# A change to a kernel

A Trainium2 kernel in raw Bass. Each change is traced through the code before it is run; then its result is given, and at the end why.

## The inputs

From the reference program:

~~~python
kernel_name = 'mk_xattn_ffn_d2_seqx_r8_b441b2'
~~~

The reference program's inputs, by name, type and shape:

~~~text
x: float32 [16, 64, 512]
ctx_4096: float32 [16, 64, 512]
pos_BxS2: int32 [16, 64]
mask_BxSxS2_ik0: int32 [16, 64, 64]
L0_xattn_Wq: float32 [512, 4096]
L0_xattn_Wk: float32 [512, 1024]
L0_xattn_Wv: float32 [512, 1024]
L0_xattn_Wo: float32 [4096, 512]
L0_ffn_w_gate: float32 [256, 512]
L0_ffn_s_wgate: float32 [256]
L0_ffn_w_up: float32 [256, 512]
L0_ffn_s_wup: float32 [256]
L0_ffn_w_down: float32 [512, 256]
L0_ffn_s_wdown: float32 [512]
L0_ffn_inv_gate: float32 [512]
L0_ffn_inv_up: float32 [512]
L0_ffn_inv_inter: float32 [256]
L1_xattn_Wq: float32 [1536, 512]
L1_xattn_Wk: float32 [384, 512]
L1_xattn_Wv: float32 [384, 512]
L1_xattn_Wo: float32 [512, 1536]
L1_ffn_gate: float32 [8, 16]
L1_ffn_kernel: float32 [512, 512]
L1_ffn_bias: float32 [512]
L1_ffn_lora_A: float32 [16, 32, 512]
L1_ffn_lora_B: float32 [16, 512, 32]
L1_ffn_lora_A_shared: float32 [32, 512]
L1_ffn_lora_B_shared: float32 [512, 32]
~~~

## The kernel

This version passes the check below. Parts that the changes do not touch are left out, as marked.

~~~python
from contextlib import ExitStack
import concourse.bass as bass
from concourse import mybir
P = 128
F32 = mybir.dt.float32
F32R = mybir.dt.float32r
BF16 = mybir.dt.bfloat16
I32 = mybir.dt.int32
U8 = mybir.dt.uint8
ALU = mybir.AluOpType
ACT = mybir.ActivationFunctionType
AX = mybir.AxisListType.X
B, S, E = 16, 64, 512
TOK = B * S
NT = TOK // P
KE = E // P
# ... lines 17 to 26 left out
class Layer:
    def __init__(self, name, groups, dim, pieces, chunks, offsets, split_slots):
        self.name, self.groups, self.dim, self.pieces, self.chunks = name, groups, dim, pieces, chunks
# ... lines 30 to 53 left out
        self.nj, self.nqk, self.nv = len(self.jobs), done, v
# ... lines 55 to 61 left out
L1 = Layer("l1", 4, 96, 2, ["K", "q0", "q1", "V", "q2"], [0, 1, 1, 2, 3], [0, 0, 0, 0, 0, 1, 1, 2])
RING = max(L0.ring, L1.ring)
def need(eng, sem, value):
    if isinstance(value, int) and value <= 0:
        return
    eng.wait_ge(sem, value)
def build(nc, x, ctxT, pos, mask, w0, o0, wf, rows_f, w1, o1, gcol, eye32, kern, bias, la, lb, las, lbs, table, out):
    with ExitStack() as ctx:
        def sb(name, shape, dt=F32):
            return ctx.enter_context(nc.sbuf_tensor(name, shape, dt))
        def sem(name):
            return ctx.enter_context(nc.semaphore(name))
# ... lines 74 to 116 left out
        ps_s = ctx.enter_context(nc.psum_tensor("ps_s", [P, 2, 4, P], F32))
        ps_t = ctx.enter_context(nc.psum_tensor("ps_t", [P, 512], F32))
        ps_a = ctx.enter_context(nc.psum_tensor("ps_a", [P, 512], F32))
        ps_y = ctx.enter_context(nc.psum_tensor("ps_y", [P, 512], F32))
        ps_p = ctx.enter_context(nc.psum_tensor("ps_p", [P, 2, 512], F32))
        ps_v = ctx.enter_context(nc.psum_tensor("ps_v", [P, 4, P], F32))
# ... lines 123 to 127 left out
        ln = {n: sem(f"ln_{n}") for n in ["stats", "aggr", "veps", "rstd", "normed", "xT_ready", "xT_hi", "xT_lo"]}
        XT = {0: 0, 2: NT, 3: 2 * NT}
        layer_sems = ["w_hi", "w_lo", "o_hi", "o_lo_pool", "o_lo_dve", "proj", "qk_ready", "vt_ready", "vT", "v_hi", "v_lo", "scores", "rowmax", "shifted", "exps", "rowsum", "rinv", "probs",
                      "probsT", "pT_hi", "pT_lo", "attnT", "at_hi", "at_lo", "y_ready", "y_added"]
        for L in (L0, L1):
# ... lines 133 to 139 left out
        r_names = ["a_loaded", "b_loaded", "k_loaded", "small_loaded", "bias_loaded", "g_cols", "g_lo", "a_hi",
                   "a_lo", "b_hi", "b_lo", "k_hi", "k_lo", "ae", "ae_hi", "ae_lo", "shared_hi", "shared_lo", "be", "be_hi",
                   "be_lo", "zero", "ax", "ax_hi", "ax_lo", "y", "biased", "final"]
        r = {n: sem(f"lora_{n}") for n in r_names}
        o_names = {L0.name: o0, L1.name: o1}
        w_names = {L0.name: w0, L1.name: w1}
# ... lines 146 to 171 left out
        inv_rows = cos[:, :].rearrange("p (m n) -> p m n", m=2)
        inv_inter = sin[:, 0:256]
        sgu_rows = [sin[:, 256:512], kt[:, 1024:1280]]
        sdown_row = sin[:, 512:1024]
        wgu_h = wh[:, 0:4, :].rearrange("p c n -> p (c n)").rearrange("p (m k i) -> p m k i", m=2, k=KE)
        wgu_l = wl[:, 0:4, :].rearrange("p c n -> p (c n)").rearrange("p (m k i) -> p m k i", m=2, k=KE)
        qTh = ath[:, :, :, :]
        iqTh = pth[:, 0:2 * 2 * P].rearrange("p (a k n) -> p a k n", a=2, k=2)
        flat_h, flat_l = (z[:, :, :, :, :].rearrange("p k b s q -> p (k b s q)") for z in (hidh, hidl))
        xf_h, xf_l = (z[:, 0:4096].rearrange("p (k n) -> p k n", k=KE) for z in (flat_h, flat_l))
        la_raw = [qc[:, 0, :], qc[:, 1, :], qs[:, 0, :], qs[:, 1, :]]
        lb_raw = [cos[:, 0:512], cos[:, 512:1024], sin[:, 0:512], sin[:, 512:1024]]
        las_raw = raw[:, 4, 0:KE * RANK]
        lbs_raw = vt[96:128, 1, :]
        bias_row = vt[:, 0, :]
        la_h, la_l = ([z[:, c, :] for c in range(4)] for z in (wh, wl))
        g_h, g_l = ([w[:, 5, 0:256], w[:, 5, 256:512], o[:, 3, 0:256], o[:, 3, 256:512]] for w, o in ((wh, oh), (wl, ol)))
        lb_h, lb_l = ([z[:, 4096 + 512 * c:4608 + 512 * c] for c in range(4)] for z in (flat_h, flat_l))
        ae_h, ae_l = (z[:, 6144:7680].rearrange("p (k m n) -> p k m n", k=KE, m=3) for z in (flat_h, flat_l))
        be_h, be_l = wh, wl
        kn_h, kn_l = ([f[:, 7680:8192], w[:, 3, :], w[:, 4, :], f[:, 4096:4608]] for f, w in ((flat_h, wh), (flat_l, wl)))
        GROUPS = [(0, 3), (3, 6), (6, 8)]
        def y_bank(t):
            return ps_s[:, t % 2, :, :].rearrange("p a b -> p (a b)")
# ... lines 196 to 202 stand in the diff
            bank = x_bank(p, t)
            if p == 3:
                return flat[:, :, P * t:P * t + P], bank.rearrange("p (k n) -> p k n", k=KE)
            return hid[:, :, 2 * t:2 * t + 2, 1, :], bank.rearrange("p (k b q) -> p k b q", k=KE, b=2)
        block = ctx.enter_context(nc.Block())
        def load(sp, L, i, src, cols, before):
            if before:
                sp.wait_ge(*before)
            sp.dma_start(raw[:, i % L.ring, 0:cols], src).then_inc(L.loaded[i % L.ring], 16)
        def load_first(sp, L, chunks):
            for c in chunks:
                load(sp, L, L.first_chunks[c], w_names[L.name][0, c, :, 0:KE * L.cols(c)], KE * L.cols(c),
                     (L.s["w_lo"], 1) if c == L.ring else None)
        def load_layer(sp, L):
            w_dram, o_dram = w_names[L.name], o_names[L.name]
            def body(g, last):
                for i, (kind, c) in enumerate(L.body_chunks):
                    if last and kind == "w":
                        continue
                    if i >= L.ring:
                        pk, pc = L.body_chunks[i - L.ring]
                        before = (L.s["w_lo"], L.nw * (g + 1) + pc + 1) if pk == "w" else o_lo(L, g, pc)
                    else:
# ... lines 226 to 231 left out
            with sp.Fori(1, L.groups - 1) as g:
                body(g, False)
            body(L.groups - 1, True)
        @block.sync
        def _(sp):
# ... lines 237 to 251 left out
            for c in range(2, 4):
                sp.wait_ge(*o_lo(L0, L0.groups - 1, c))
# ... lines 254 to 257 left out
            sp.wait_ge(L0.s["cosined"], L0.nqk * L0.groups)
            sp.wait_ge(L0.s["sined"], L0.nqk * L0.groups)
            sp.wait_ge(L0.s["scores"], NT * L0.groups)
# ... lines 261 to 264 left out
            load_first(sp, L1, range(L1.nw))
            load_layer(sp, L1)
            sp.wait_ge(f["o"], NT)
            sp.wait_ge(f["u"], NT)
            sp.wait_ge(f["added"], NT)
            sp.wait_ge(ln["xT_ready"], XT[2] + NT)
            for dst, c in ((qc, 0), (qs, 2)):
                sp.dma_start(dst[:, :, :], la[:, c:c + 2, :]).then_inc(r["a_loaded"], 16)
            for dst, c in ((cos, 0), (sin, 2)):
                sp.dma_start(dst[:, :], lb[:, c * E:c * E + 2 * E]).then_inc(r["b_loaded"], 16)
            sp.wait_ge(f["w_lo"], 6)
            sp.dma_start(las_raw, las).then_inc(r["small_loaded"], 16)
            sp.wait_ge(L1.s["vT"], L1.nv * L1.groups)
            sp.dma_start(lbs_raw, lbs).then_inc(r["small_loaded"], 16)
            sp.dma_start(bias_row, bias.partition_broadcast(P)).then_inc(r["bias_loaded"], 16)
            for c in range(1, 3):
                sp.wait_ge(*o_lo(L1, L1.groups - 1, c))
            sp.dma_start(raw[:, 0:4, :], kern).then_inc(r["k_loaded"], 16)
            for t in range(NT):
                sp.wait_ge(r["final"], t + 1)
                sp.dma_start(out[t], qs[:, t % 2, :]).then_inc(s[f"out_stored{t % 2}"], 16)
            for i in range(2):
                sp.wait_ge(s[f"out_stored{i}"], 16 * (NT // 2))
        def product(pe, dst, ops, n, total, frees=None):
            for i, (a, b) in enumerate(ops):
                last = pe.matmul(dst, a, b, start=(n == 0 and i == 0), stop=(n == total - 1 and i == len(ops) - 1))
            return last
        def three(ah, al, bh, bl):
# ... lines 293 to 299 stand in the diff
        def pe_job(pe, L, g, j):
            prev = L.jobs[(j.n - 2) % L.nj]
            pg = g if j.n >= 2 else g - 1
            if prev.kind == "V":
                need(pe, L.s["vt_ready"], L.nv * pg + prev.own + 1)
            elif L.rope:
                need(pe, L.s["swapped"], 2 * (L.nqk * pg + prev.own + 1))
                need(pe, L.s["cosined"], L.nqk * pg + prev.own + 1)
            else:
                need(pe, L.s["qk_ready"], L.nqk * pg + prev.done)
            pe.wait_ge(L.s["w_lo"], L.nw * g + j.chunk + 1)
            for k in range(KE):
                if j.kind == "q" or L is L0:
                    src = 1 if j.kind == "q" else 0
                    rh, rl = (t[:, k, 8 * j.half:8 * j.half + 8, src, :] for t in (hidh, hidl))
                else:
                    b0 = 8 * j.half + 4 * j.piece
                    rh, rl = (t[:, k, b0:b0 + 4, :, :] for t in (hidh, hidl))
                ops = three(w_view(wh, L, j.chunk, k), w_view(wl, L, j.chunk, k), rh, rl)
                last = product(pe, ps_p[0:L.cols(j.chunk), j.n % 2, :], ops, k, KE)
            last.then_inc(L.s["proj"], 1)
        def pe_vT(pe, L, g, j):
            n = L.nv * g + j.own
            pe.wait_ge(L.s["vt_ready"], n + 1)
            need(pe, L.s["v_lo"], n)
            for i in range(4):
                last = pe.transpose(ps_v[:, i, 0:L.dim], vt[0:L.dim, j.own % 2, i * P:i * P + P],
                                    ident[0:L.dim, 0:L.dim])
            last.then_inc(L.s["vT"], 1)
        def pe_scores(pe, L, g, t):
            u = NT * g + t
            need(pe, L.s["shifted"], u - 1)
            if t == 0:
                pe.wait_ge(L.s["qk_ready"], L.nqk * g + L.nqk // 2)
            if t == 3 and L is L0:
                pe.wait_ge(L.s["qk_ready"], L.nqk * g + L.nqk // 2 + 1)
            if t == 4:
                pe.wait_ge(L.s["qk_ready"], L.nqk * g + L.nqk)
            for i in range(4):
                pair, b = (i // 2, i % 2) if L is L0 else (i % 2, i // 2)
                at = (2 * t + b) * S
                keys = kt[0:L.dim, at * L.pieces:at * L.pieces + P]
                last = pe.matmul(ps_s[:, t % 2, i, :], qt[0:L.dim, 2 * t + b, 2 * pair:2 * pair + 2, :], keys,
                                 start=True, stop=True)
            last.then_inc(L.s["scores"], 1)
        def pe_probsT(pe, L, g, t):
# ... lines 346 to 348 left out
            need(pe, L.s["pT_lo"], (2 if L is L0 else 1) * u)
            for i in range(2 if L is L0 else 4):
                last = pe.transpose(ps_t[:, i * P:i * P + P], sm[:, t % 2, i * P:i * P + P], ident[:, :])
            last.then_inc(L.s["probsT"], 1)
        def pe_attend(pe, L, g, t):
# ... lines 354 to 356 left out
            pe.wait_ge(L.s["pT_lo"], per * (u + 1))
# ... lines 358 to 362 left out
            if L is L0:
                last = product(pe, ps_a[:, :], three(v_view(vh, L)[:, t, :], v_view(vl, L)[:, t, :], pth[:, :], ptl[:, :]), 0, 1)
            else:
                for b in range(2):
                    c = slice(256 * b, 256 * b + 256)
                    last = product(pe, ps_a[0:L.dim, c], three(v_view(vh, L)[:, 2 * t + b, :], v_view(vl, L)[:, 2 * t + b, :],
                                                               pth[:, c], ptl[:, c]), 0, 1)
            last.then_inc(L.s["attnT"], 1)
        def pe_output(pe, L, g, t):
# ... lines 372 to 377 left out
            for c in range(L.no):
                ops = three(ath[:, t % 2, c, :], atl[:, t % 2, c, :], oh[:, c, :], ol[:, c, :])
                last = product(pe, ps_y[:, :], ops, c, L.no)
# ... lines 381 to 410 left out
        def pe_first(pe, L, p, slots_of):
            for t in slots_of:
                pe.wait_ge(ln["xT_lo"], XT[p] + (NT // 2 if t <= 4 else NT))
# ... lines 414 to 420 left out
        def pe_layer(pe, L, p, beside_last):
# ... lines 422 to 427 left out
            with pe.Fori(1, L.groups - 1) as g:
                for t in range(NT):
                    pe_slot(pe, L, g, t, False, False)
            for t in range(NT):
                pe_slot(pe, L, L.groups - 1, t, False, True)
                beside_last(t)
            pe_output(pe, L, L.groups - 1, NT - 1)
        @block.tensor
        def _(pe):
            def rope_tables(half):
                pe.wait_ge(s["onehot"], 4 * (half + 1))
                need(pe, s["rope_out"], 2 * half)
                for c in range(2):
                    for k in range(4):
                        ops = [(tabh[:, k, c, :], oh[:, k, :]), (tabl[:, k, c, :], oh[:, k, :])]
                        last = product(pe, ps_s[:, c].rearrange("p a b -> p (a b)"), ops, k, 4)
# ... lines 444 to 452 left out
            for t in range(4):
                pe_transpose_x(pe, 0, t)
            for t in (2, 3):
                pe_first(pe, L0, 0, [t])
                pe_transpose_x(pe, 0, 2 * t)
                pe_transpose_x(pe, 0, 2 * t + 1)
# ... lines 459 to 461 left out
            def quant_T(t):
                for m in range(2):
                    pe.wait_ge(f["q"], 2 * t + m + 1)
                    need(pe, f["qT_ok"], 2 * t + m - 1)
                    for k in range(KE):
                        last = pe.transpose(ps_p[:, m, k * P:k * P + P], slots[:, 2 * m + t % 2, k * P:k * P + P], ident[:, :])
                    last.then_inc(f["qT"], 1)
            def gate_up(t):
                need(pe, f["u"], t)
                for m in range(2):
                    pe.wait_ge(f["qT_ok"], 2 * t + m + 1)
                    for k in range(KE):
                        ops = [(qTh[:, m, k, :], wgu_h[:, m, k, :]), (qTh[:, m, k, :], wgu_l[:, m, k, :])]
                        last = product(pe, ps_a[:, INTER * m:INTER * m + INTER], ops, k, KE)
                last.then_inc(f["gu"], 1)
            def inter_T(t):
                pe.wait_ge(f["iq"], t + 1)
                need(pe, f["iqT_ok"], t)
                for k in range(2):
                    last = pe.transpose(ps_t[:, k * P:k * P + P], slots[:, 6, INTER * (t % 2) + k * P:INTER * (t % 2) + k * P + P], ident[:, :])
                last.then_inc(f["iqT"], 1)
            def down(t):
                pe.wait_ge(f["iqT_ok"], t + 1)
                need(pe, f["down_scaled"], t)
                for k in range(2):
                    ops = [(iqTh[:, t % 2, k, :], wh[:, 4 + k, :]), (iqTh[:, t % 2, k, :], wl[:, 4 + k, :])]
                    last = product(pe, ps_y[:, :], ops, k, 2)
                last.then_inc(f["down"], 1)
            pe.wait_ge(f["w_lo"], 6)
            pe.wait_ge(L0.s["shifted"], NT * L0.groups)
            for i in range(NT + 3):
                if i >= 3:
                    pe_transpose_x(pe, 2, i - 3)
                if i < NT:
                    quant_T(i)
                    gate_up(i)
                else:
                    if i == NT:
                        pe.wait_ge(f["qT_ok"], 2 * NT)
                    pe_first(pe, L1, 2, [i - NT + 1])
                if 1 <= i <= NT:
                    inter_T(i - 1)
                    down(i - 1)
            pe_first(pe, L1, 2, range(4, 7))
            pe.wait_ge(f["iqT_ok"], NT)
            pe.wait_ge(f["down_scaled"], NT)
            def set_A(pair):
# ... lines 509 to 516 stand in the diff
                        last = product(pe, pv[:, 256 * (m % 2):256 * (m % 2) + 256], three(ah, al, g_h[c], g_l[c]), c, 4)
                last.then_inc(r["ae"], 1)
# ... lines 519 to 530 stand in the diff
                    set_A(t - 3)
                if t >= 5:
                    set_B(t - 5)
# ... lines 534 to 545 stand in the diff
                pe.wait_ge(ln["xT_lo"], XT[3] + t1)
                need(pe, r["ax_lo"], 4 * m)
                for k in range(KE):
# ... lines 549 to 554 stand in the diff
                    for k in range(KE):
                        lh, ll = (z[:, k, P * t:P * t + P] for z in (xf_h, xf_l))
# ... lines 557 to 562 stand in the diff
                        pe_transpose_x(pe, 3, 6 + t)
        def act_copy_hi(act, dst, src):
            return act.activation(dst, src, ACT.Copy)
        def act_hi_x(act, p, t):
            act.wait_ge(ln["xT_ready"], XT[p] + t + 1)
            dst, src = x_dst(p, t, hidh, xf_h)
            act.activation(dst, src, ACT.Copy).then_inc(ln["xT_hi"], 1)
        def chunk_count(L, g, i):
            return (2 if i % L.ring == L.ring - 1 else 1) + 2 * g + i // L.ring + 1
        def old_readers(L, g, i):
            kind, c = L.body_chunks[i]
            if kind == "o":
                return L.s["y_ready"], NT * g
            final = max(j.n for j in L.jobs if j.chunk == c)
            return L.s["proj"], L.nj * g + final + 1
        def loads_before_ffn(ring):
            last = [i for i, c in enumerate(L0.body_chunks) if c[0] == "o" and i % L0.ring == ring]
            return (2 if ring == L0.ring - 1 else 1) + 2 * (L0.groups - 1) + len(last)
        def split_ends(L, i, w, o):
            kind, c = L.body_chunks[i]
            n = KE * L.cols(c) if kind == "w" else 512
            return raw[:, i % L.ring, 0:n], (w if kind == "w" else o)[:, c, 0:n]
        def act_first_splits(act, L, chunks):
            for c in chunks:
# ... lines 587 to 589 left out
                act.activation(dst, src, ACT.Copy).then_inc(L.s["w_hi"], 1)
        def act_splits(act, L, g, t, wanted):
            for i, (kind, c) in enumerate(L.body_chunks):
# ... lines 593 to 597 left out
                act.activation(dst, src, ACT.Copy).then_inc(L.s["w_hi" if kind == "w" else "o_hi"], 1)
        def act_job(act, L, g, j):
            act.wait_ge(L.s["proj"], L.nj * g + j.n + 1)
            src = ps_p[0:L.dim, j.n % 2, :]
            if j.kind == "V":
                n = L.nv * g + j.own
                need(act, L.s["vT"], n - 1)
                act.activation(vt[0:L.dim, j.own % 2, :], src, ACT.Copy).then_inc(L.s["vt_ready"], 1)
                return
            n = L.nqk * g + j.own
            if L.rope:
                need(act, L.s["qk_ready"], n - 1)
                for h in range(2):
                    act.activation(qs[64 * h:64 * h + 64, j.own % 2, :], ps_p[64 - 64 * h:128 - 64 * h, j.n % 2, :],
                                   ACT.Copy).then_inc(L.s["swapped"], 1)
            else:
                need(act, L.s["scores"], NT * (g - 1) + 4 if j.half == 0 else NT * g)
                act.activation(dest(L, j), by_batch(src), ACT.Copy).then_inc(L.s["qk_ready"], 1)
                if j.kind == "q":
                    act.activation(qt[32 * j.head:32 * j.head + 32, 8 * j.half:8 * j.half + 8, 3, :],
                                   by_batch(ps_p[96:128, j.n % 2, :]), ACT.Copy).then_inc(L.s["qk_ready"], 1)
# ... lines 619 to 621 left out
        def act_v(act, L, g, j):
            act.wait_ge(L.s["vT"], L.nv * g + j.own + 1)
            need(act, L.s["attnT"], NT * (g - 1) + 4 if j.half == 0 else NT * g)
            act.activation(v_dst(vh, L, j), ps_v[:, :, 0:L.dim], ACT.Copy).then_inc(L.s["v_hi"], 1)
# ... lines 626 to 630 left out
        def act_probsT(act, L, g, t):
# ... lines 632 to 634 left out
            if L is L0:
                for b in range(2):
                    act.activation(pth[64 * b:64 * b + 64, 256 * b:256 * b + 256], ps_t[64 * b:64 * b + 64, 0:256],
                                   ACT.Copy).then_inc(L.s["pT_hi"], 1)
            else:
                act.activation(pth[:, :], ps_t[:, :], ACT.Copy).then_inc(L.s["pT_hi"], 1)
# ... lines 641 to 647 left out
        def act_attn(act, L, g, t):
# ... lines 649 to 651 left out
            for src, dst in attn_ends(L, t, ath):
                act.activation(dst, src, ACT.Copy).then_inc(L.s["at_hi"], 1)
# ... lines 654 to 687 left out
        def act_layer(act, L, beside_last):
# ... lines 689 to 693 left out
            with act.Fori(1, L.groups - 1) as g:
                for t in range(NT):
                    act_slot(act, L, g, t, False, False)
            for t in range(NT):
                act_slot(act, L, L.groups - 1, t, False, True)
                beside_last(t)
        @block.scalar
        def _(act):
            act.wait_ge(s["table_loaded"], 16)
            act.activation(vh[:, 0:1024], table_raw, ACT.Copy).then_inc(s["table_hi"], 1)
            act_first_splits(act, L0, range(1))
            for k in range(KE):
                act.wait_ge(s[f"ctx_loaded{k // 2}"], 16)
                act.activation(hidh[:, k, :, 0, :], ctx_raw[:, k, :].rearrange("p (b q) -> p b q", b=B), ACT.Copy)\
                   .then_inc(s["ctx_hi"], 1)
            act_first_splits(act, L0, range(1, 2))
            def rope_tables(half):
                for c, dst in enumerate((cos, sin)):
                    act.wait_ge(s["rope_ps"], 2 * half + c + 1)
                    act.activation(dst[:, 512 * half:512 * half + 512], ps_s[:, c].rearrange("p a b -> p (a b)"),
                                   ACT.Copy).then_inc(s["rope_out"], 1)
# ... lines 715 to 718 left out
            for t in range(4):
                act_hi_x(act, 0, t)
            act_first_splits(act, L0, range(2, L0.nw))
            for t in (2, 3):
                act_first(act, L0, [t])
                act_hi_x(act, 0, 2 * t)
                act_hi_x(act, 0, 2 * t + 1)
            act_first(act, L0, range(4, 7))
            def ffn_weights(t):
                if t < 6:
                    if t == 0:
                        act.wait_ge(L0.s["proj"], L0.nj * L0.groups)
                    act.wait_ge(L0.loaded[t % RING], 16 * (loads_before_ffn(t % RING) + t // RING + 1))
                    act.activation(wh[:, t, :], raw[:, t % RING, :], ACT.Copy).then_inc(f["w_hi"], 1)
            act_layer(act, L0, ffn_weights)
            def scaled(t):
                for m in range(2):
                    act.wait_ge(f["rscale"], t + 1)
                    act.activation(slots[:, 2 * m + t % 2, :], slots[:, 2 * m + t % 2, :], ACT.Copy,
                                   scale=rscale[:, t % 2, m:m + 1], bias=ROUND).then_inc(f["scaled"], 1)
            def gate_exp(t):
# ... lines 740 to 742 left out
                act.activation(slots[:, 5, 0:256], slots[:, 5, 0:256], ACT.Copy, bias=1.0).then_inc(f["e"], 1)
            def quant_out(t):
                for m in range(2):
                    act.wait_ge(f["qT"], 2 * t + m + 1)
                    need(act, f["gu"], t)
                    act.activation(qTh[:, m, :, :], ps_p[:, m, :].rearrange("p (k n) -> p k n", k=KE), ACT.Copy,
                                   bias=-ROUND).then_inc(f["qT_ok"], 1)
            def iscaled(t):
                act.wait_ge(f["irscale"], t + 1)
                c = slice(INTER * (t % 2), INTER * (t % 2) + INTER)
                act.activation(slots[:, 6, c], slots[:, 6, c], ACT.Copy, scale=rscale[:, 2 + t % 2, 2:3],
                               bias=ROUND).then_inc(f["iscaled"], 1)
            def inter_out(t):
                act.wait_ge(f["iqT"], t + 1)
                act.activation(iqTh[:, t % 2, :, :], ps_t[:, 0:256].rearrange("p (k n) -> p k n", k=2), ACT.Copy,
                               bias=-ROUND).then_inc(f["iqT_ok"], 1)
            def down_scaled(t):
                act.wait_ge(f["down"], t + 1)
                need(act, f["added"], t - 1)
                act.activation(qs[:, t % 2, :], ps_y[:, :], ACT.Copy, scale=qscale[:, t, 2:3]).then_inc(f["down_scaled"], 1)
            act.wait_ge(L0.s["y_ready"], NT * L0.groups)
            for i in range(NT + 3):
# ... lines 765 to 770 left out
                if i == NT:
                    act.wait_ge(f["gu"], NT)
                    act_first_splits(act, L1, range(0, 4))
                if i >= 3:
                    act_hi_x(act, 2, i - 3)
# ... lines 776 to 779 left out
                if i >= NT:
                    act_first(act, L1, [i - NT + 1])
                if 1 <= i <= NT:
                    inter_out(i - 1)
                if i == NT + 1:
                    act_first_splits(act, L1, range(4, 5))
            act_first(act, L1, range(4, 7))
            def hi_A():
                act.wait_ge(L1.s["proj"], L1.nj * L1.groups)
                act.wait_ge(r["a_loaded"], 32)
                for c in range(4):
                    act.activation(la_h[c], la_raw[c], ACT.Copy).then_inc(r["a_hi"], 1)
            def hi_B():
                act.wait_ge(r["b_loaded"], 32)
                for c in range(4):
                    act.activation(lb_h[c], lb_raw[c], ACT.Copy).then_inc(r["b_hi"], 1)
            def hi_kernel(chunks):
                act.wait_ge(r["k_loaded"], 16)
                for k in chunks:
                    act.activation(kn_h[k], raw[:, k, :], ACT.Copy).then_inc(r["k_hi"], 1)
            def hi_shared_A():
                act.wait_ge(r["small_loaded"], 32)
                for m, (t0, t1) in enumerate(GROUPS):
                    at = RANK * (t1 - t0)
                    act.activation(ae_h[:, :, m, at:at + RANK], las_raw.rearrange("p (k n) -> p k n", k=KE), ACT.Copy)\
                       .then_inc(r["shared_hi"], 1)
            def hi_shared_B():
                act.wait_ge(r["ae"], 2)
                for m, (t0, t1) in enumerate(GROUPS):
                    at = RANK * (t1 - t0)
# ... lines 810 to 823 stand in the diff
                    hi_A()
                if t == 2:
                    hi_B()
                    hi_shared_A()
                if 4 <= t <= 5:
                    hi_set_A(t - 4)
                if t >= 6:
                    hi_set_B(t - 6)
                if t >= 5:
                    act_hi_x(act, 3, t - 5)
                if t == 5:
                    hi_shared_B()
                if t == 5:
                    hi_kernel([0, 1, 2])
            act_layer(act, L1, beside_l1)
            hi_set_B(2)
            act_hi_x(act, 3, 3)
            hi_kernel([3])
# ... lines 842 to 849 stand in the diff
                for i in range(n):
                    rr, cc = slice(RANK * i, RANK * i + RANK), slice(P * i, P * i + P)
                    act.activation(ath[rr, 0, i, :], ps_a[rr, cc], ACT.Copy).then_inc(r["ax_hi"], 1)
                at = RANK * n
# ... lines 854 to 860 stand in the diff
        def dve_norm(dve, p, t):
            n = NT * p + t + 1
            dve.bn_stats(stats[:, t, :], xres[:, t, :]).then_inc(ln["stats"], 1)
            dve.wait_ge(ln["stats"], n)
            dve.bn_aggr(mv[:, t, :], stats[:, t, :]).then_inc(ln["aggr"], 1)
            dve.wait_ge(ln["aggr"], n)
            dve.tensor_scalar(veps[:, t:t + 1], mv[:, t, 1:2], EPS, None, ALU.add).then_inc(ln["veps"], 1)
        def ctx_lo(eng, k):
            sub_lo(eng, hidl[:, k, :, 0, :], ctx_raw[:, k, :].rearrange("p (b q) -> p b q", b=B), hidh[:, k, :, 0, :])\
                .then_inc(s["ctx_lo"], 1)
        def normed_x(eng, p, t):
            eng.wait_ge(ln["rstd"], NT * p + t + 1)
            need(eng, ln["xT_ready"], XT[p] + t - 1)
            eng.tensor_scalar(x_normed(p, t), xres[:, t, :], mv[:, t, 0:1], rstd[:, t:t + 1], ALU.subtract, ALU.mult)\
               .then_inc(ln["normed"], 1)
        def dve_lo_x(dve, p, t):
            dve.wait_ge(ln["xT_hi"], XT[p] + t + 1)
            dst, src = x_dst(p, t, hidl, xf_l)
            sub_lo(dve, dst, src, x_dst(p, t, hidh, xf_h)[0]).then_inc(ln["xT_lo"], 1)
        def dve_cos(dve, L, g, j):
            dve.wait_ge(L.s["swapped"], 2 * (L.nqk * g + j.own + 1))
            dve.tensor_tensor(qc[:, j.own % 2, :], ps_p[:, j.n % 2, :], cos[:, 512 * j.half:512 * j.half + 512], ALU.mult)\
               .then_inc(L.s["cosined"], 1)
        def dve_rope(dve, L, g, j):
            n = L.nqk * g + j.own
# ... lines 886 to 888 left out
            dve.tensor_tensor(dest(L, j), by_batch(qc[:, j.own % 2, :]), by_batch(qs[:, j.own % 2, :]), ALU.add).then_inc(L.s["qk_ready"], 1)
        def dve_v(dve, L, g, j):
            dve.wait_ge(L.s["v_hi"], L.nv * g + j.own + 1)
            sub_lo(dve, v_dst(vl, L, j), ps_v[:, :, 0:L.dim], v_dst(vh, L, j)).then_inc(L.s["v_lo"], 1)
        def dve_front(dve, L, g, t):
# ... lines 894 to 898 left out
            src = ps_s[:, t % 2, :, 0:keys]
# ... lines 900 to 921 left out
        def dve_probsT(dve, L, g, t):
            u = NT * g + t
            if L is L0:
                for b in range(2):
                    dve.wait_ge(L.s["pT_hi"], 2 * u + b + 1)
                    rr, cc = slice(64 * b, 64 * b + 64), slice(256 * b, 256 * b + 256)
                    sub_lo(dve, ptl[rr, cc], ps_t[rr, 0:256], pth[rr, cc]).then_inc(L.s["pT_lo"], 1)
            else:
                dve.wait_ge(L.s["pT_hi"], u + 1)
                sub_lo(dve, ptl[:, :], ps_t[:, :], pth[:, :]).then_inc(L.s["pT_lo"], 1)
        def dve_attn(dve, L, g, t):
            u = NT * g + t
            dve.wait_ge(L.s["at_hi"], L.at * (u + 1))
            for (src, dst), (_, hi) in zip(attn_ends(L, t, atl), attn_ends(L, t, ath)):
                sub_lo(dve, dst, src, hi).then_inc(L.s["at_lo"], 1)
        def dve_splits(dve, L, g):
            for c in range(1, L.no, 2):
                dve.wait_ge(L.s["o_hi"], L.no * g + c + 1)
                src, dst = split_ends(L, c, wl, ol)
                sub_lo(dve, dst, src, oh[:, c, :]).then_inc(L.s["o_lo_dve"], 1)
# ... lines 942 to 1001 left out
        def dve_layer(dve, L, after_y, beside_last, ahead=lambda t: None):
            dve_front(dve, L, 0, 0)
            dve_front(dve, L, 0, 1)
            dve_sum(dve, L, 0, 0)
            dve_first(dve, L, [7])
            for t in range(NT):
                dve_slot(dve, L, 0, t, True, False)
            with dve.Fori(1, L.groups - 1) as g:
                for t in range(NT):
                    dve_slot(dve, L, g, t, False, False)
            for t in range(NT):
                dve_slot(dve, L, L.groups - 1, t, False, True)
                beside_last(t)
                if t > 1:
                    after_y(t - 2)
            for t in range(NT - 2, NT):
                dve_y(dve, L, L.groups - 1, t)
                after_y(t)
                ahead(t)
        @block.vector
        def _(dve):
# ... lines 1023 to 1037 left out
            sub_lo(dve, vl[:, 0:1024], table_raw, vh[:, 0:1024]).then_inc(s["table_lo"], 1)
# ... lines 1039 to 1053 left out
            def norms(t0, t1):
                for t in range(t0, t1 + 2):
                    if t < t1:
                        dve.wait_ge(s[f"x_loaded{t // 4}"], 16)
                        dve.bn_stats(stats[:, t, :], xres[:, t, :]).then_inc(ln["stats"], 1)
                    if t0 <= t - 1 < t1:
                        dve.wait_ge(ln["stats"], t)
                        dve.bn_aggr(mv[:, t - 1, :], stats[:, t - 1, :]).then_inc(ln["aggr"], 1)
                    if t0 <= t - 2:
                        dve.wait_ge(ln["aggr"], t - 1)
                        dve.tensor_scalar(veps[:, t - 2:t - 1], mv[:, t - 2, 1:2], EPS, None, ALU.add).then_inc(ln["veps"], 1)
            norms(0, 4)
            normed_x(dve, 0, 0)
            normed_x(dve, 0, 1)
            dve.wait_ge(s["rope_out"], 4)
            dve_cos(dve, L0, 0, L0.jobs[1])
            normed_x(dve, 0, 2)
            normed_x(dve, 0, 3)
            for t in range(4):
                dve_lo_x(dve, 0, t)
            dve_rope(dve, L0, 0, L0.jobs[1])
            norms(4, 8)
            for t in (2, 3):
                normed_x(dve, 0, 2 * t)
                normed_x(dve, 0, 2 * t + 1)
                dve_first(dve, L0, [t])
                dve_lo_x(dve, 0, 2 * t)
                dve_lo_x(dve, 0, 2 * t + 1)
# ... lines 1082 to 1085 left out
            sub_lo(dve, gcl[:, :, :], gcols[:, :, :], gch[:, :, :]).then_inc(r["g_cols"], 1)
            def xb(t):
                return slots[:, 7, 256 * (t % 2):256 * (t % 2) + 256].bitcast(BF16)
            def normed(t):
                dve.wait_ge(ln["rstd"], NT + t + 1)
# ... lines 1091 to 1093 left out
            def after_l0(t):
                dve.wait_ge(L0.s["y_added"], NT * (L0.groups - 1) + t + 1)
                dve_norm(dve, 1, t)
                if t == NT - 3:
                    dve.wait_ge(L0.s["scores"], NT * L0.groups)
                    normed(0)
            dve_layer(dve, L0, after_l0, lambda t: None)
# ... lines 1101 to 1150 left out
            dve.wait_ge(s["ffn_rows"], 6 * 16)
            for i in range(NT + 3):
                if i + 1 < NT:
                    normed(i + 1)
                if i < NT:
                    quant_scale(i)
                if 1 <= i <= NT:
                    gate_up_scaled(i - 1)
                if i < NT:
                    quant(i)
                if 1 <= i <= NT:
                    swiglu(i - 1)
                if i >= 3:
                    dve_lo_x(dve, 2, i - 3)
                if 1 <= i <= NT:
                    inter_scale(i - 1)
                if 2 <= i <= NT + 1:
                    added(i - 2)
                    dve.wait_ge(f["added"], i - 1)
                    dve_norm(dve, 2, i - 2)
                if 1 <= i <= NT:
                    inter_quant(i - 1)
                if 2 <= i <= NT + 1:
                    normed_x(dve, 2, i - 2)
# ... lines 1175 to 1188 stand in the diff
                for m, (t0, t1) in enumerate(GROUPS):
                    at = RANK * (t1 - t0)
                    if part == 0:
                        last = sub_lo(dve, ae_l[:, :, m, at:at + RANK], las_raw.rearrange("p (k n) -> p k n", k=KE),
                                      ae_h[:, :, m, at:at + RANK])
                    else:
                        last = sub_lo(dve, be_l[at:at + RANK, m, :], lbs_raw, be_h[at:at + RANK, m, :])
                last.then_inc(r["shared_lo"], 1)
            def beside_l1(t):
                if 4 <= t <= 5:
                    lo_set_A(t - 4)
                if t >= 6:
                    lo_set_B(t - 6)
                if t == 3:
                    dve.wait_ge(r["a_lo"], 4)
                    lo_shared(0)
                if t >= 3:
                    normed_x(dve, 3, t - 3)
                if t >= 5:
                    dve_lo_x(dve, 3, t - 5)
                if t == 6:
                    lo_shared(1)
            def after_l1(t):
                dve.wait_ge(L1.s["y_added"], NT * (L1.groups - 1) + t + 1)
                dve_norm(dve, 3, t)
# ... lines 1214 to 1222 stand in the diff
                if m == 0 or m == 2:
                    need(dve, r["y"], t0)
                    dve.memset(ath[:, 0, :, :].bitcast(F32), 0.0).then_inc(r["zero"], 1)
                    dve.memset(atl[:, 0, :, :].bitcast(F32), 0.0).then_inc(r["zero"], 1)
                dve.wait_ge(r["zero"], 2 + 2 * (m // 2))
                dve.wait_ge(r["ax_hi"], 4 * (m + 1))
                for i in range(n):
                    rr, cc = slice(RANK * i, RANK * i + RANK), slice(P * i, P * i + P)
                    sub_lo(dve, atl[rr, 0, i, :], ps_a[rr, cc], ath[rr, 0, i, :]).then_inc(r["ax_lo"], 1)
# ... lines 1232 to 1237 stand in the diff
                    dve.tensor_tensor(qs[:, t % 2, :], y_bank(t), bias_row, ALU.add).then_inc(r["biased"], 1)
                    dve.wait_ge(r["biased"], t + 1)
                    dve.tensor_tensor(qs[:, t % 2, :], qs[:, t % 2, :], xres[:, t, :], ALU.add).then_inc(r["final"], 1)
                    if t < 2:
                        dve_lo_x(dve, 3, 6 + t)
        def pool_rstd(pool, p, t):
            pool.wait_ge(ln["veps"], NT * p + t + 1)
            pool.tensor_tensor(rstd[:, t:t + 1], veps[:, t:t + 1], mhalf[:, t:t + 1], ALU.pow).then_inc(ln["rstd"], 1)
        def pool_first_splits(pool, L, chunks):
            for c in chunks:
                i = L.first_chunks[c]
                pool.wait_ge(L.s["w_hi"], c + 1)
                src, dst = split_ends(L, i, wl, ol)
                sub_lo(pool, dst, src, split_ends(L, i, wh, oh)[1]).then_inc(L.s["w_lo"], 1)
        def pool_splits(pool, L, g, t, wanted):
            for i, (kind, c) in enumerate(L.body_chunks):
                if L.split_slots[i] != t or kind != wanted or (kind == "o" and c % 2):
                    continue
                if kind == "w":
                    pool.wait_ge(L.s["w_hi"], L.nw * (g + 1) + c + 1)
                else:
                    pool.wait_ge(L.s["o_hi"], L.no * g + c + 1)
                src, dst = split_ends(L, i, wl, ol)
                sub_lo(pool, dst, src, split_ends(L, i, wh, oh)[1])\
                    .then_inc(L.s["w_lo" if kind == "w" else "o_lo_pool"], 1)
        def pool_sin(pool, L, g, j):
            n = L.nqk * g + j.own
# ... lines 1265 to 1289 left out
        def pool_layer(pool, L, beside_last):
# ... lines 1291 to 1301 left out
            with pool.Fori(1, L.groups - 1) as g:
                for t in range(NT):
                    pool_slot(pool, L, g, t, False, False)
            for t in range(NT):
                pool_slot(pool, L, L.groups - 1, t, False, True)
                beside_last(t)
        @block.gpsimd
        def _(pool):
# ... lines 1310 to 1337 left out
            def beside_l0(t):
                if t < 6:
                    pool.wait_ge(f["w_hi"], t + 1)
                    sub_lo(pool, wl[:, t, :], raw[:, t % RING, :], wh[:, t, :]).then_inc(f["w_lo"], 1)
# ... lines 1342 to 1348 left out
            for i in range(NT + 3):
# ... lines 1350 to 1355 left out
                if i == NT:
                    pool_first_splits(pool, L1, range(0, 1))
# ... lines 1358 to 1365 left out
                if i >= NT:
                    c = 1 + (i - NT)
                    pool_first_splits(pool, L1, range(c, c + 1 if i < NT + 2 else L1.nw))
            operands = {"a": (la_raw, la_h, la_l), "b": (lb_raw, lb_h, lb_l), "k": ([raw[:, k, :] for k in range(KE)], kn_h, kn_l)}
            def beside_l1(t):
                if t > 1:
                    pool_rstd(pool, 3, t - 2)
                for name, c in {1: ["a0", "a1", "a2"], 2: ["a3", "b0"], 3: ["b1", "b2"], 4: ["b3"], 6: ["k0", "k1"], 7: ["k2"]}.get(t, []):
                    srcs, his, los = operands[name]
                    pool.wait_ge(r[name + "_hi"], int(c) + 1)
                    sub_lo(pool, los[int(c)], srcs[int(c)], his[int(c)]).then_inc(r[name + "_lo"], 1)
            pool.wait_ge(r["g_cols"], 2)
            pool.wait_ge(f["down"], NT)
            pool.wait_ge(L0.s["y_ready"], NT * L0.groups)
# ... lines 1380 to 1385 left out
            pool_layer(pool, L1, beside_l1)
# ... lines 1387 to 1389 left out
            sub_lo(pool, kn_l[3], raw[:, 3, :], kn_h[3]).then_inc(r["k_lo"], 1)
def kernel(x, ctx_4096, pos_BxS2, mask_BxSxS2_ik0, L0_xattn_Wq, L0_xattn_Wk, L0_xattn_Wv, L0_xattn_Wo, L0_ffn_w_gate,
# ... lines 1392 to 1400 left out
    def group_weights(L, wq, wk, wv):
        q = tall(wq).reshape(P, KE, L.groups, 4, L.dim).transpose(2, 3, 0, 1, 4)
        k = tall(wk).reshape(P, KE, L.groups, L.dim).transpose(2, 0, 1, 3)
        v = tall(wv).reshape(P, KE, L.groups, L.dim).transpose(2, 0, 1, 3)
        if L.full:
            w = np.stack([v, k, q[:, 0], q[:, 1], q[:, 2], q[:, 3]], axis=1)
            return w.reshape(L.groups, 6, P, KE * L.dim)
        w = np.zeros((L.groups, L.nw, P, KE * P), q.dtype)
        for c, name in enumerate(L.chunks):
            if name in "KV":
                w[:, c, :, :KE * L.dim] = (k if name == "K" else v).reshape(L.groups, P, -1)
            else:
                i = int(name[1])
                w[:, c] = np.concatenate([q[:, i], q[:, 3, :, :, 32 * i:32 * i + 32]], axis=-1).reshape(L.groups, P, -1)
        return w
    def thirds(wo):
        wo = wo.reshape(L1.groups, 4, L1.dim, E)
# ... lines 1418 to 1428 left out
    arrays = {
# ... lines 1430 to 1434 left out
        "o0": a(L0_xattn_Wo).reshape(L0.groups, 4, L0.dim, E),
# ... lines 1436 to 1438 left out
        "w1": group_weights(L1, a(L1_xattn_Wq).T, a(L1_xattn_Wk).T, a(L1_xattn_Wv).T),
# ... lines 1440 to 1457 left out
~~~

## The check

Each version is built for the chip and then run in the instruction-level simulator with its race detector on. The run must end, and the outputs must be finite and agree with the reference within bounds. A version can fail by a data race, a semaphore race, a deadlock, NaN or inf, wrong values, a read of memory that it has not written, or a refusal by the build. The simulator fills memory that was never written with NaN and refuses most reads of bytes that still belong to an earlier tile. The race detector takes semaphore waits and drains, with what follows from them, as order. Queue order serves between TensorE's matmuls and transposes, except in the row-tile case below; on another engine it does not order a compute instruction's write after an earlier compute instruction's read, whatever the distance. It also counts as data races, when nothing orders them, two engines on one PSUM bank and 32-partition quadrant, reads included; two matmuls from different row tiles of one tiling mode into one bank and quadrant; and two Pool instructions in which different Q7 cores both read or both write the same 16 partitions, the cores being counted from each operand's start partition. A wait on an engine's compute instruction covers its earlier compute instructions. Most reads of SBUF or PSUM bytes last written under another tensor's name are refused, padding included.

## Change 1, to the kernel above

~~~diff
--- before.py
+++ after.py
@@ -196,7 +196,13 @@
         def x_bank(p, t):
             if p == 0 and t % 4 > 1:
                 return (ps_a, ps_y)[t % 2][:, :]
-            return ps_p[:, t % 2, :] if p == 3 else ps_s[:, t % 2, :, :].rearrange("p a b -> p (a b)")
+            if p == 3:
+                return ps_t[:, :] if t > 4 and t % 2 else ps_p[:, 0, :]
+            return ps_s[:, t % 2, :, :].rearrange("p a b -> p (a b)")
+        def x_bank_user(p, t):
+            return t - (4 if p == 0 else 1 if p == 3 and t <= 4 else 2)
+        def set_bank(n):
+            return (ps_v[:, :, :].rearrange("p a b -> p (a b)"), ps_p[:, 1, :])[n % 2]
         def x_normed(p, t):
             return (sm if p == 0 else qc)[:, t % 2, :]
         def x_dst(p, t, hid, flat):
@@ -293,7 +299,7 @@
             return [(ah, bh), (ah, bl), (al, bh)]
         def pe_transpose_x(pe, p, t):
             pe.wait_ge(ln["normed"], XT[p] + t + 1)
-            need(pe, ln["xT_lo"], XT[p] + t - (3 if p == 0 else 1))
+            need(pe, ln["xT_lo"], XT[p] + x_bank_user(p, t) + 1)
             for k in range(KE):
                 last = pe.transpose(x_bank(p, t)[:, k * P:k * P + P], x_normed(p, t)[:, k * P:k * P + P], ident[:, :])
             last.then_inc(ln["xT_ready"], 1)
@@ -509,8 +515,9 @@
                 if pair == 0:
                     pe.wait_ge(r["g_lo"], 1)
                     pe.wait_ge(r["a_lo"], 4)
-                pv = ps_v[:, :, :].rearrange("p a b -> p (a b)")
-                need(pe, r["ae_lo"], 3 * pair)
+                if pair == 1:
+                    pe.wait_ge(L1.s["qk_ready"], L1.nqk * L1.groups)
+                pv = set_bank(pair)
                 for m in (2 * pair, 2 * pair + 1):
                     for c in range(4):
                         ah, al = (z[c][:, m * P:m * P + P] for z in (la_h, la_l))
@@ -519,12 +526,11 @@
             def set_B(m):
                 t0, t1 = GROUPS[m]
                 pe.wait_ge(r["b_lo"], 4)
-                pe.wait_ge(r["ae_lo"], 6)
-                need(pe, r["be_lo"], m)
+                pe.wait_ge(*((r["ae_lo"], 3 * m + 3) if m < 2 else (r["be_lo"], m - 1)))
                 rows = RANK * (t1 - t0)
                 for c in range(4):
                     ah, al = (z[c][:, RANK * t0:RANK * t1] for z in (g_h, g_l))
-                    last = product(pe, ps_v[0:rows, :, :].rearrange("p a b -> p (a b)"), three(ah, al, lb_h[c], lb_l[c]), c, 4)
+                    last = product(pe, set_bank(m)[0:rows, :], three(ah, al, lb_h[c], lb_l[c]), c, 4)
                 last.then_inc(r["be"], 1)
             def beside_l1(t):
                 if 3 <= t <= 4:
@@ -534,12 +540,10 @@
                 if t >= 4:
                     pe_transpose_x(pe, 3, t - 4)
             pe_layer(pe, L1, 2, beside_l1)
-            for t in range(4, 6):
-                pe_transpose_x(pe, 3, t)
+            pe_transpose_x(pe, 3, 4)
+            pe.wait_ge(L1.s["pT_lo"], NT * L1.groups)
             pe.wait_ge(r["ae_lo"], 6)
-            pe.wait_ge(r["be_lo"], 3)
             pe.wait_ge(r["shared_lo"], 2)
-            pe.wait_ge(r["k_lo"], KE)
             pe.wait_ge(L1.s["at_lo"], L1.at * NT * L1.groups)
             pe.wait_ge(L1.s["shifted"], NT * L1.groups)
             for m, (t0, t1) in enumerate(GROUPS):
@@ -549,6 +553,9 @@
                     rh, rl = (z[:, k, P * t0:P * t1] for z in (xf_h, xf_l))
                     last = product(pe, ps_a[:, 0:P * (t1 - t0)], three(ae_h[:, k, m, :], ae_l[:, k, m, :], rh, rl), k, KE)
                 last.then_inc(r["ax"], 1)
+                if m == 0:
+                    pe_transpose_x(pe, 3, 5)
+                    pe.wait_ge(r["k_lo"], KE)
                 rows = RANK * (t1 - t0 + 1)
                 for t in range(t0, t1):
                     need(pe, r["biased"], t - 1)
@@ -557,6 +564,7 @@
                         product(pe, y_bank(t), three(lh, ll, kn_h[k], kn_l[k]), k, KE + 1)
                     if t == t0:
                         pe.wait_ge(r["ax_lo"], 4 * (m + 1))
+                        pe.wait_ge(r["be_lo"], 3)
                     lh, ll = (z[0:rows, 0, t - t0, :] for z in (ath, atl))
                     product(pe, y_bank(t), three(lh, ll, be_h[0:rows, m, :], be_l[0:rows, m, :]), KE, KE + 1).then_inc(r["y"], 1)
                     if t < 2:
@@ -810,14 +818,14 @@
                     act.activation(be_h[at:at + RANK, m, :], lbs_raw, ACT.Copy).then_inc(r["shared_hi"], 1)
             def hi_set_A(pair):
                 act.wait_ge(r["ae"], pair + 1)
-                src = ps_v[:, :, :].rearrange("p a b -> p (a b)").rearrange("p (k n) -> p k n", k=2)
+                src = set_bank(pair).rearrange("p (k n) -> p k n", k=2)
                 for m, (t0, t1) in enumerate(GROUPS):
                     act.activation(ae_h[:, 2 * pair:2 * pair + 2, m, 0:RANK * (t1 - t0)], src[:, :, RANK * t0:RANK * t1], ACT.Copy)\
                        .then_inc(r["ae_hi"], 1)
             def hi_set_B(m):
                 act.wait_ge(r["be"], m + 1)
                 rows = RANK * (GROUPS[m][1] - GROUPS[m][0])
-                act.activation(be_h[0:rows, m, :], ps_v[0:rows, :, :].rearrange("p a b -> p (a b)"), ACT.Copy)\
+                act.activation(be_h[0:rows, m, :], set_bank(m)[0:rows, :], ACT.Copy)\
                    .then_inc(r["be_hi"], 1)
             def beside_l1(t):
                 if t == 1:
@@ -842,8 +850,6 @@
             act_hi_x(act, 3, 4)
             for m, (t0, t1) in enumerate(GROUPS):
                 n = t1 - t0
-                if m == 0:
-                    act_hi_x(act, 3, 5)
                 act.wait_ge(r["ax"], m + 1)
                 need(act, r["y"], t0)
                 act.wait_ge(r["zero"], 2 + 2 * (m // 2))
@@ -854,7 +860,7 @@
                 act.activation(ath[at:at + RANK, 0, 0:n, :], ps_a[at:at + RANK, 0:P * n].rearrange("p (i q) -> p i q", i=n),
                                ACT.Copy).then_inc(r["ax_hi"], 1 if n == 3 else 2)
                 if m == 0:
-                    for t in range(6, 8):
+                    for t in range(5, 8):
                         act_hi_x(act, 3, t)
         def sub_lo(eng, dst, src, hi):
             return eng.tensor_tensor(dst, src, hi.bitcast(F32), ALU.subtract)
@@ -1175,14 +1181,14 @@
             dve_first(dve, L1, range(4, 7))
             def lo_set_A(pair):
                 dve.wait_ge(r["ae_hi"], 3 * pair + 3)
-                src = ps_v[:, :, :].rearrange("p a b -> p (a b)").rearrange("p (k n) -> p k n", k=2)
+                src = set_bank(pair).rearrange("p (k n) -> p k n", k=2)
                 for m, (t0, t1) in enumerate(GROUPS):
                     c = (slice(None), slice(2 * pair, 2 * pair + 2), m, slice(0, RANK * (t1 - t0)))
                     sub_lo(dve, ae_l[c], src[:, :, RANK * t0:RANK * t1], ae_h[c]).then_inc(r["ae_lo"], 1)
             def lo_set_B(m):
                 dve.wait_ge(r["be_hi"], m + 1)
                 rows = RANK * (GROUPS[m][1] - GROUPS[m][0])
-                sub_lo(dve, be_l[0:rows, m, :], ps_v[0:rows, :, :].rearrange("p a b -> p (a b)"), be_h[0:rows, m, :])\
+                sub_lo(dve, be_l[0:rows, m, :], set_bank(m)[0:rows, :], be_h[0:rows, m, :])\
                     .then_inc(r["be_lo"], 1)
             def lo_shared(part):
                 dve.wait_ge(r["shared_hi"], 3 * part + 3)
@@ -1214,9 +1220,7 @@
             dve_layer(dve, L1, after_l1, beside_l1, lambda t: normed_x(dve, 3, t - 1))
             lo_set_B(2)
             dve_lo_x(dve, 3, 3)
-            normed_x(dve, 3, NT - 1)
             dve_lo_x(dve, 3, 4)
-            dve_lo_x(dve, 3, 5)
             dve.wait_ge(r["bias_loaded"], 16)
             for m, (t0, t1) in enumerate(GROUPS):
                 n = t1 - t0
@@ -1232,6 +1236,9 @@
                 at = RANK * n
                 sub_lo(dve, atl[at:at + RANK, 0, 0:n, :], ps_a[at:at + RANK, 0:P * n].rearrange("p (i q) -> p i q", i=n),
                        ath[at:at + RANK, 0, 0:n, :]).then_inc(r["ax_lo"], 1 if n == 3 else 2)
+                if m == 0:
+                    normed_x(dve, 3, NT - 1)
+                    dve_lo_x(dve, 3, 5)
                 for t in range(t0, t1):
                     dve.wait_ge(r["y"], t + 1)
                     need(dve, s[f"out_stored{t % 2}"], 16 * (t // 2))
~~~

### Trace

1. The hunks in order.
 - `x_bank`: for p=3, x tiles 0–4 and 6 use `ps_p[:, 0, :]`, and 5 and 7 use `ps_t`. New `x_bank_user` and `set_bank` (even `ps_v`, odd `ps_p[:, 1, :]`).
 - `pe_transpose_x`: wait on `xT_lo` becomes `XT[p] + x_bank_user(p, t) + 1`.
 - `set_A`: the `ae_lo` wait goes, pair 1 waits `qk_ready`, bank from `set_bank`.
 - `set_B`: waits `ae_lo` 3 or 6, or `be_lo` 1, bank from `set_bank`.
 - PE tail: transposes 4 and 5 split; 5 moves after the first `ax`; a `pT_lo` wait is added; the `k_lo` and `be_lo` waits move later.
 - ACT: `hi_set_A`/`hi_set_B` read `set_bank`; `act_hi_x` of 5 moves after the m=0 copies.
 - DVE: `lo_set_A`/`lo_set_B` read `set_bank`; `normed_x` of 7 and `dve_lo_x` of 5 move after the m=0 `ax_lo`. The `ahead` lambda is unchanged.

2. Bank reuse arithmetic. For p=0, t-4+1 = t-3, as before; for p=2, t-2+1 = t-1, as before. For p=3 with `XT[3]` = 16: t=0..4 wait for 16+t, t=5 waits 20, t=6 waits 21, t=7 waits 22. Tile 6 reuses tile 4's bank (21 covers the read of 4) and tile 7 reuses tile 5's (22 covers 5). The banks are protected. The waits for t=1..4 are one higher than the old 16+t-1, because one bank now serves them all.

3. Does `set_A(1)` overwrite `ps_p[:, 1, :]` while a projection is still being read from it? `pe.wait_ge(L1.s["qk_ready"], L1.nqk * L1.groups)` waits for every q/K copy that ACT makes. A V copy is covered by `pe_vT`, which waits on `vt_ready`, and its call site is left out. The chunk order ends with q2, so the final ACT increment presumably comes after V. `pe_scores` at t == 4 already waits the same value, so the added wait asks nothing late.

4. Do the set banks rotate safely? `set_A(0)` and `set_B(0)` share `ps_v`, with `ae_lo` ≥ 3 between them, the three DVE reads of pair 0. `set_A(1)` and `set_B(1)` share `ps_p[:, 1, :]`, with `ae_lo` ≥ 6. `set_B(2)` waits `be_lo` ≥ 1, the DVE read of `set_B(0)`. DVE waits for `ae_hi`/`be_hi` first, so ACT's reads are covered too.

5. `be_h` is `wh`, whose chunks 0..2 are also `la_h`. Could `hi_set_B(0)` write `wh` while `set_A(1)` still reads it, now that `set_B(0)` asks only for `ae_lo` 3? `hi_set_B(0)` waits `be` ≥ 1, put on `set_B(0)`'s last matmul, which is issued after `set_A(1)`. The Trainium skill (TensorE) states that matmuls start and complete in program order, so that increment covers the earlier reads. No hazard.

6. The stricter transpose waits inside the last group. PE `beside_l1(4)`: tile 0 waits 16, which pass 2 has already supplied. PE `beside_l1(5)`: tile 1 waits `xT_lo` 17, which is `dve_lo_x(dve, 3, 0)` in DVE's `beside_l1(5)`. Before it stand `lo_set_A(1)` (PE had waited for it in this same slot in the earlier version) and `normed_x(3, 2)`, which needs `xT_ready` 17, given by tile 0. ACT's `act_hi_x(3, 0)` is in its own slot 5. This proceeds.
 PE slot 6: tile 2 waits 18, DVE slot 6 gives it; `normed_x(3, 3)` needs `xT_ready` 18, given by tile 1. PE slot 7: tile 3 waits 19, DVE slot 7 gives it through `dve_lo_x(3, 2)`; `normed_x(3, 4)` before it needs 19, given by tile 2. All three proceed.

7. After the layer PE runs `pe_transpose_x(pe, 3, 4)`. It waits `normed` ≥ 21, met by `normed_x(3, 4)` in DVE slot 7, and `xT_lo` ≥ 16 + 3 + 1 = 20. Who makes the twentieth increment? Pass 0 gives 8 and pass 2 gives 8. In pass 3, `if t >= 5: dve_lo_x(dve, 3, t - 5)` gives three, for a count of 19. The next is `dve_lo_x(dve, 3, 3)`, standing after `dve_layer(...)` and `lo_set_B(2)`.

8. Can DVE leave `dve_layer`? Its tail runs t = 6 and 7: `dve_y`, `after_y(t)`, `ahead(t)`, with `ahead` = `normed_x(dve, 3, t - 1)`.
 t=6: `normed_x(3, 5)` needs `xT_ready` ≥ 16+5-1 = 20. Tiles 0..3 give 20, so it passes.
 t=7: `normed_x(3, 6)` needs `need(eng, ln["xT_ready"], XT[p] + t - 1)` = 21. Passes 0 and 2 give 16 and tiles 0..3 give 4; the twenty-first is tile 4's transpose. It really is required, because tile 6 overwrites `qc[:, 0, :]`, which tile 4's transpose reads.
 So DVE stands at `xT_ready` ≥ 21 with `xT_lo` at 19, and PE stands at `xT_lo` ≥ 20 with `xT_ready` at 20. PE's next `xT_ready` increment is the blocked transpose itself; DVE's next `xT_lo` increment lies behind the blocked `normed_x`.

9. Could another engine break the circle? ACT raises only `xT_hi` through `act_hi_x(act, 3, 3)`, and every printed p=3 `xT_lo` increment is in `dve_lo_x` on DVE. The old wait for tile 4 was 16+4-1 = 19, met in DVE slot 7, which is how the earlier order went through. Nothing printed supplies a twentieth increment elsewhere.

10. The remaining places, briefly. `pT_lo` ≥ 32 before tile 5 covers the last reads of `ps_t` by ACT and DVE. Tile 5's `normed` 22 is issued before the blocked instruction. The moved `be_lo` ≥ 3 and `k_lo` waits still precede the matmuls that use those operands. The new operands are fp32 PSUM banks on PE, ACT and DVE, all legal.

11. Weighing. The bank rotation and `wh` reuse close by explicit waits or matmul order. The tail does not: PE's tile 4 transpose and DVE's `normed_x(3, 6)` each wait for an increment behind the other, by fixed counts, on every schedule. No earlier fault was found, so a run that never ends is forecast.

Verdict before the run: it deadlocks (chance of passing: 3 in 100).

### Result

The version deadlocked.

~~~text
DeadlockException: Deadlock detected!
simulate(): machine quiescent with 20 timeline(s) still parked — deadlock:
  core 0 I-329: parked on SemWait { wait: SyncWait { sync_type: semaphore, id: 255, ant_name: Some("lora_final"), wait_mode: sem_ge_imm, wait_value: Some(1), wait_reg: None }, receive_overhead_ns: 0 }
  core 0 I-3929: parked on SemWait { wait: SyncWait { sync_type: semaphore, id: 133, ant_name: Some("ln_xT_lo"), wait_mode: sem_ge_imm, wait_value: Some(20), wait_reg: None }, receive_overhead_ns: 29 }
  core 0 I-5559: parked on SemWait { wait: SyncWait { sync_type: semaphore, id: 131, ant_name: Some("ln_xT_ready"), wait_mode: sem_ge_imm, wait_value: Some(21), wait_reg: None }, receive_overhead_ns: 8 }
  core 0 I-7731: parked on SemWait { wait: SyncWait { sync_type: semaphore, id: 131, ant_name: Some("ln_xT_ready"), wait_mode: sem_ge_imm, wait_value: Some(21), wait_reg: None }, receive_overhead_ns: 7 }
[cut]
~~~

## Trying a fix

Step 8 found it: PE's tile 4 transpose is parked on `ln_xT_lo` 20, while DVE's `normed_x(dve, 3, 6)` needs `ln_xT_ready` 21. The two parks on 21 fit it and `act_hi_x(act, 3, 4)`; SP's `lora_final` 1 follows. The message is cut.

~~~diff
--- before.py
+++ after.py
@@ -1218,7 +1218,8 @@
                 dve.wait_ge(L1.s["y_added"], NT * (L1.groups - 1) + t + 1)
                 dve_norm(dve, 3, t)
-            dve_layer(dve, L1, after_l1, beside_l1, lambda t: normed_x(dve, 3, t - 1))
+            dve_layer(dve, L1, after_l1, beside_l1, lambda t: normed_x(dve, 3, t - 1) if t < NT - 1 else None)
             lo_set_B(2)
             dve_lo_x(dve, 3, 3)
+            normed_x(dve, 3, NT - 2)
             dve_lo_x(dve, 3, 4)
             dve.wait_ge(r["bias_loaded"], 16)
~~~

`dve_lo_x(dve, 3, 3)` now precedes `normed_x(dve, 3, 6)`, so `xT_lo` reaches 20, tile 4 is transposed and `xT_ready` reaches 21. `dve_lo_x(dve, 3, 4)` gives 21 for tile 6, and tile 5 needs only 20. Tiles 6 and 7 of `normed_x` stay in order, so no count changes meaning. The risk left is a race in the new bank rotation that the deadlock hid, or a dependence in left-out tail lines; both look small. Chance of passing: 88 in 100.

The patched version passed the check.

The run confirms that moving `normed_x(dve, 3, 6)` behind `dve_lo_x(dve, 3, 3)` breaks the circle and that the race detector accepts the rest, in the simulator; the patched version was not run on a chip. It cures the fault: no wait is weakened and the bank rotation stays. Given up is preparing tile 6 inside the layer's tail; `lo_set_B(2)` still stands before the twentieth `xT_lo` increment.

## Why change 1 failed

The rule is arithmetic in the code: an increment that stands behind its own engine's wait comes only once that wait is met, so two engines whose waits each need an increment behind the other's wait never go on. Here the twentieth `xT_lo` stands behind DVE's wait for `xT_ready` 21, and the twenty-first `xT_ready` behind PE's wait for `xT_lo` 20. The Trainium skill (debugging hangs) lists unsatisfiable semaphore waits as a cause of a kernel hang, so a chip would hang too (not run). Before the change two alternating banks protected these lines: tile 4 needed only the evacuation of tile 2, which DVE makes inside the layer.

The trace in hindsight. Steps 7 and 8 decided it and hold; the counts of increments already made come from the code, not from the message. Step 9 is borne out: no other engine broke the circle.

Step 3 leaned on left-out lines: "presumably comes after V" is a guess about the job order. The deadlocked run stopped at tile 4 and settled neither the moved waits of step 10 nor the later tiles. The patched version keeps them, the bank rotation of step 4 and the `wh` reuse of step 5, and passed with the race detector on.

To carry over. When tiles that alternated between two banks are put on one, each transpose waits for one evacuation more, so recount at the end of the loop whether that evacuation stands, on its own engine, behind an instruction that waits for the same transpose.
